# Cross-attention followed by a routed mixture-of-experts feed-forward with shared experts

A Trainium2 kernel in raw Bass, and a series of changes to it. Each change is traced through the code, then its result is given.

A software-pipelined loop over `i` from -5 to 41 (to 42 on ACT and DVE) carries 32 batches through attention: each step does a different stage for a different batch, with matmuls and transposes on PE, statistics and residual adds on DVE, and normalizations and copies on ACT. Every four batches form a group, eight groups in all; DVE ranks the routing scores, PE counts rows per expert in `count_rows`, DVE turns the counts into rows in `place`, and Pool sends the token rows out by indirect DMA. Shared-expert work for the first `FIRST` groups runs inside the loop; the expert tiles follow, and then the remaining groups, whose results are added into `X` and stored. The PSUM tensor `q_ps` is used in turn by the query matmuls, the logits matmuls and `COUNTS`. Counting semaphores such as `q_ready`, `lg_ready`, `off_done` and `off_ready` order the engines.

## The inputs

The reference program's inputs, by name, type and shape:

~~~text
x: float32 [32, 112, 256]
ctx_768: float32 [32, 375, 192]
L0_xattn_ln1_g: float32 [256]
L0_xattn_ln1_b: float32 [256]
L0_xattn_ln2_g: float32 [192]
L0_xattn_ln2_b: float32 [192]
L0_xattn_Wq: float32 [256, 256]
L0_xattn_bq: float32 [256]
L0_xattn_Wk: float32 [192, 256]
L0_xattn_bk: float32 [256]
L0_xattn_Wv: float32 [192, 256]
L0_xattn_bv: float32 [256]
L0_xattn_Wo: float32 [256, 256]
L0_xattn_bo: float32 [256]
L0_ffn_gate_w: float32 [8, 256]
L0_ffn_lb_bias: float32 [8]
L0_ffn_expert_gate_w: float32 [8, 128, 256]
L0_ffn_expert_up_w: float32 [8, 128, 256]
L0_ffn_expert_down_w: float32 [8, 256, 128]
L0_ffn_shared_gate_w: float32 [256, 256]
L0_ffn_shared_up_w: float32 [256, 256]
L0_ffn_shared_down_w: float32 [256, 256]
~~~

## The kernel

This version passes the check below. Parts that the changes do not touch are left out, as marked.

~~~python
from contextlib import ExitStack
import math
import concourse.bass as bass
from concourse import mybir
F32 = mybir.dt.float32
F32R = mybir.dt.float32r
BF16 = mybir.dt.bfloat16
I32 = mybir.dt.int32
ALU = mybir.AluOpType
ACT = mybir.ActivationFunctionType
AX = mybir.AxisListType
EPS = 1e-5
NOWHERE = float(2 ** 20)
GROUP = 4
TILE = 128
def attention_and_experts(nc, x, ctx_in, wq_t, wq, wk_t, wk, wv_t, wv, wo, g2_rows, columns, b2_columns,
                          bo, gate_w_t, lb_rows, gate_up_t, down_t, region_rows, expert_ids, tile_ids, tile_starts,
                          token_ids, row_ids,
                          expert_rows, token_rows, out):
    B, T, D = x.shape
    K, DC = ctx_in.shape[1:]
    KT = 3
    KP = K // KT
    DT = D // 128
    FA = DC + 2
    FH = FA // 2
    E = lb_rows.shape[1]
    UNITS = down_t.shape[1]
    SHARED = UNITS - E
    BLOCK = GROUP * T
    NB = B // GROUP
    R = B * T
    NT = tile_ids.shape[1]
    NK = tile_starts.shape[1]
    SW = token_rows.shape[1]
    SCALE = float(D) ** -0.5
    CHUNKS = 8
    CHUNK = gate_up_t.shape[1] // CHUNKS
    RING = 16
    PAIRS = NT // 2
    FIELD = 4
    GATE_UP = DT * 2 * 128
    FIRST = 4
    FETCHES = 5
    WEIGHTS_IN = 30
    FROM, UPTO = 16512, 229344
    STEPS = 31
    LAST = 42
    assert T * GROUP == BLOCK and KP * KT == K and B == 32
    x_rows = x.rearrange("b t d -> t b d")
    out_rows = out.rearrange("b t d -> t b d")
    ctx_rows = ctx_in.rearrange("b (p t) d -> p b t d", t=KT)
    top = ExitStack()
    with top:
        where = {}
        free = [FROM]
        def over(other, name, shape, dt=F32, skip=0):
            where[name] = where[other] + skip
            size = math.prod(shape[1:]) * (2 if dt is BF16 else 4)
            return nc.alloc_sbuf_tensor_at(name, shape, dt, offset=where[name]), where[name] + size
        def sb(name, shape, dt=F32):
            where[""] = free[0]
            tensor, end = over("", name, shape, dt)
            free[0] = -(-end // 32) * 32
            assert free[0] <= UPTO
            return tensor
        def ps(name, shape):
            return top.enter_context(nc.psum_tensor(name, shape, F32))
        def sem(name):
            return top.enter_context(nc.semaphore(name))
        def need(eng, s, n):
            if n > 0:
                eng.wait_ge(s, n)
        def valid(b):
            return 0 <= b < B
        def pair(p):
            return 0 <= p < PAIRS
        X = sb("x_sb", [T, B, D])
        XNT = sb("xn_t_all", [128, DT, B * T])
        GUH = sb("gate_up_hi", [128, 2 * DT * UNITS, 128], F32R)
        GUL = sb("gate_up_lo", [128, 2 * DT * UNITS, 128], F32R)
        ROUTE = sb("route", [T, 2, B, E])
        ID = sb("identity", [128, 128])
        ER = sb("region_first", [128, E])
        BEFORE = sb("before", [128, E, E])
        TOKEN = sb("token_ids_sb", [T, B])
        SLOT = sb("send_rows", [T, B, 2], I32)
        ONES = sb("ones", [T, 128])
        ONESB = sb("ones_bf", [T, T], BF16)
        TRIB = sb("earlier_bf", [T, T], BF16)
        TS = sb("tile_starts_sb", [128, NK])
        EI = sb("expert_ids_sb", [128, E])
        ROWI = sb("row_ids_sb", [128, 1])
        EX = sb("exp_minus", [T, GROUP, E])
        EX1 = sb("one_plus_exp", [T, GROUP, E])
        SC = sb("route_scores", [T, GROUP, E])
        GT = sb("greater", [T, GROUP, E, E])
        GE = sb("greater_equal", [T, GROUP, E, E])
        AHEAD = sb("is_ahead", [T, GROUP, E, E])
        RK = sb("rank", [T, GROUP, E])
        SELB = sb("selected_bf", [T, GROUP, E], BF16)
        BASE = sb("region_next", [T, E])
        ROWS = sb("region_rows_group", [T, GROUP, E])
        CH = sb("chosen_rows", [T, GROUP, E])
        CMAX = sb("chosen_max", [T, GROUP])
        CSUM = sb("chosen_sum", [T, GROUP])
        SS = sb("selected_scores", [T, GROUP, E])
        SM = sb("score_sum", [T, GROUP])
        SE = sb("score_sum_eps", [T, GROUP])
        SI = sb("score_sum_inv", [T, GROUP])
        COL = sb("columns_sb", [128, 5, DT])
        B2C = sb("b2_columns_sb", [DC // 2, 2])
        LBR = sb("lb_rows_sb", [T, E])
        GW = sb("gate_w_sb", [128, DT, E])
        G2 = sb("g2_sb", [128, DC])
        WKA = sb("wk_aug", [128, DT, FA])
        WVA = sb("wv_aug", [128, DT, FA])
        G1S = sb("g1_scaled", [128, DT])
        TQ = sb("q_bias", [128, DT])
        A = sb("a_sb", [128, DT, FA])
        C = sb("c_sb", [FH, 2])
        VO = sb("vo_sb", [FH, 2, D])
        HALF = sb("minus_half", [128, 5])
        STG = sb("stage", [128, 2, CHUNK])
        ST = sb("stats", [128, 5, 6])
        MV = sb("mean_var", [128, 4, 5, 2])
        VE = sb("var_eps", [128, 4, 5])
        RS = sb("rstd", [128, 4, 5])
        NM = sb("minus_mean_rstd", [128, 4, 5])
        NMAX = sb("minus_max", [T, 4])
        L = sb("row_sum", [T, 4])
        RL = sb("row_sum_inv", [T, 4])
        LG = sb("logits_sb", [T, GROUP, E])
        RAW = sb("ctx_raw", [KP, 4, KT, DC])
# ... lines 135 to 137 left out
        QT = sb("q_t", [FH, 2, 2, 2 * T])
        X2T = sb("ctx_norm_t", [FH, 2, 2, K])
        P = sb("probs", [T, 2, K])
        PT = sb("probs_t", [KP, 2, KT, T])
        CT = sb("context_t", [FH, 2, 2, T])
        XNS = sb("xn_t", [128, DT, BLOCK])
        SEND = sb("send", [128, RING, SW])
        WDH = sb("down_hi", [128, SHARED, D], F32R)
        WDL = sb("down_lo", [128, SHARED, D], F32R)
        XSH = sb("xn_hi", [128, 2, DT, BLOCK], F32R)
        XSL = sb("xn_lo", [128, 2, DT, BLOCK], F32R)
        HH0 = sb("hidden_hi", [128, 2, BLOCK], F32R)
        PART = sb("totals_parts", [T, 2, E])
        TOT = sb("totals", [128, 2, E])
        CNT = sb("counts", [128, E])
        INV = sb("counts_inv", [128, E])
        OF = sb("of_expert", [128, 3, E])
        TC = sb("tile_counts", [128, E])
        TE = sb("tile_end", [128, E])
        PAST = sb("past", [NT, E])
        TX = sb("tile_expert", [NT, 1])
        OH = sb("one_hot", [NT, E])
        OFT = sb("of_tile_parts", [NT, 3, E])
        MINE3 = sb("of_tile", [NT, 3])
        ROWF = sb("tile_row_f", [NT, 1])
        FROMF = sb("tile_from_f", [NT, 1])
        TILES = sb("tiles", [NT, 4])
        TROW = sb("tile_row", [1, NT], I32)
        TAB = sb("tile_table", [1, PAIRS + 4], I32)
        EVEN = sb("even_units", [1, PAIRS])
        PK = sb("tile_units", [1, PAIRS])
        TABF = sb("tile_table_f", [1, PAIRS + 4])
        DEST = sb("row_to", [128, 4, 2], I32)
        SECOND = sb("is_second", [128, 2, 2])
        DESTF = sb("row_to_f", [128, 2, 2])
        WQT, _ = over("xn_t", "wq_t_sb", [128, DT, D])
        WKT, _ = over("xn_t", "wk_t_sb", [128, DT, DC], skip=4 * DT * D)
        WVT, _ = over("x_norm_t", "wv_t_sb", [128, DT, DC])
        WQ, _ = over("stage", "wq_sb", [128, DT, D])
        WO, _ = over("stage", "wo_sb", [128, DT, D], skip=4 * CHUNK)
        WK, _ = over("x_norm", "wk_sb", [DC // 2, 2, D])
        WV, _ = over("x_norm", "wv_sb", [DC // 2, 2, D], skip=8 * D)
        SG, _ = over("stage", "silu", [128, 2, BLOCK])
        WDS, _ = over("stage", "down_shared", [128, SHARED, D])
# ... lines 182 to 188 left out
        def hh(n, u):
            return (HH0, HH1)[n % 2][:, u, :]
        def hl(n, u):
            return HL1[:, u, :] if n % 2 else (HL00, HL01)[u][:, :]
        EXPERT = E * D
        WDE, end = over("ctx_raw", "down_experts", [128, E, D])
        assert end + 12 * NT <= where["ctx_norm"]
        MINE, SKIP, WMT = (over("down_experts", name, [128, NT], skip=4 * EXPERT + 4 * a * NT)[0]
                           for a, name in enumerate(("tile_mine", "tile_skip", "tile_weight")))
        WDEH, _ = over("x_norm", "down_experts_hi", [128, E, D], F32R)
# ... lines 199 to 202 left out
        TSG, _ = over("xn_t", "tile_silu", [128, 2, 2, TILE])
        XT, _ = over("ctx_norm", "tile", [TILE, 4, 2, SW])
        XTH, _ = over("send", "tile_t_hi", [128, 2, 4 * TILE], F32R)
        XTL, _ = over("send", "tile_t_lo", [128, 2, 4 * TILE], F32R, 32 * TILE)
        YO, _ = over("send", "tile_out", [TILE, 2, 2, D], skip=64 * TILE)
        THH, _ = over("send", "tile_hidden_t_hi", [128, 2, 2 * TILE], F32R, 96 * TILE)
# ... lines 209 to 214 left out
        BACK = [over(*b)[0] for b in
# ... lines 216 to 225 left out
        LOGITS = 2 * 2 * T
        COUNTS = q_ps[0:T, 0:(GROUP + 1) * E]
        TOTALS = tr_ps[:, 0:2 * E]
        SPREAD = tr_ps[:, 0:4 * NT].rearrange("p (a n) -> p a n", n=NT)
# ... lines 230 to 296 left out
        rows_ready = sem("rows_ready")
        off_ready = sem("off_ready")
        choosing = sem("choosing")
        slot_ready = sem("slot_ready")
# ... lines 301 to 323 left out
        tthi_ready = sem("tile_t_hi_ready")
        ttlo_ready = sem("tile_t_lo_ready")
        tg_done = sem("tile_gate_up_done")
        tsilu_ready = sem("tile_silu_ready")
        th_ready = sem("tile_hidden_ready")
        tht_done = sem("tile_hidden_t_done")
        thhi_ready = sem("tile_hidden_hi_ready")
        thlo_ready = sem("tile_hidden_lo_ready")
        ty_done = sem("tile_out_done")
        ty_ready = sem("tile_out_ready")
        ty_sent = [sem(f"tile_out_sent{j}") for j in range(2)]
        second_ready = sem("second_ready")
        destf_ready = sem("destf_ready")
        dest_ready = sem("dest_ready")
        returned = [sem(f"returned{j}") for j in range(FETCHES)]
        added = sem("added_returned")
        stored = sem("stored")
        def routed(k, i):
            first = (10, 11, 12, 13)[k]
            s, late = divmod(i - first, GROUP)
            if late == 0 and 0 <= s < NB - 2:
                return [s]
            tail = {(0, 34): [NB - 2], (1, 34): [NB - 2], (2, 35): [NB - 2], (3, 36): [NB - 2],
                    (0, 38): [NB - 1], (1, 38): [NB - 1], (2, 38): [NB - 1], (3, 39): [NB - 1]}
            return tail.get((k, i), [])
        def counted(i):
            return sum(len(routed(3, j)) for j in range(-5, i))
        def sends(i):
            if i < 14:
                return []
            if i < 34:
                return [i - 14]
            return {34: [20, 21], 35: [22, 23], 37: [24, 25], 38: [26, 27], 40: [28, 29], 41: [30, 31]}.get(i, [])
        def half(i):
            k = i - STEPS
            return divmod(k, SHARED) if 0 <= k < SHARED * FIRST else None
        block = top.enter_context(nc.Block())
        N_SETUP = 14
        @block.sync
        def _(sp):
            two = lambda a: a.rearrange("(t p) n -> p t n", t=2)
            for dst, src in ((WKT[:, :, :], two(wk_t)), (G2[:, :], g2_rows), (COL[:, :, :], columns),
                             (WQ[:, :, :], two(wq)), (B2C[:, :], b2_columns), (WK[:, :, :], two(wk)),
                             (WV[:, :, :], two(wv))):
                sp.dma_start(dst, src).then_inc(setup_full, 16)
            sp.dma_start(X[:, 0:GROUP, :], x_rows[:, 0:GROUP, :]).then_inc(x_first, 16)
            for j in range(4):
                sp.dma_start(RAW[:, j, :, :], ctx_rows[:, j, :, :]).then_inc(raw_full[j], 16)
            sp.dma_start(X[:, GROUP:B, :], x_rows[:, GROUP:B, :]).then_inc(x_rest, 16)
            for dst, src in ((EI, expert_ids), (TS, tile_starts), (ROWI, row_ids)):
                sp.dma_start(dst[:, :], src).then_inc(consts_full, 16)
            sp.wait_ge(vo_ready, 2)
# ... lines 376 to 402 left out
            sp.wait_ge(ct_done, B)
            sp.wait_ge(d_done, FIRST)
            sp.wait_ge(table_ready, 3)
            def load(p):
                need(sp, tt_done, p - 3)
                need(sp, destf_ready, p - 3)
                for k in range(2):
                    row = sp.value_load(TROW[0:1, 2 * p + k:2 * p + k + 1], min_val=0, max_val=E * R - TILE)
                    sp.dma_start(XT[:, p % 4, k, :], token_rows[bass.ds(row, TILE), :])\
                        .then_inc(tile_full[p % 4], 16)
# ... lines 413 to 418 left out
            def fetch(n):
                need(sp, added, 2 * (n - FETCHES + 1))
                for w in range(2):
                    sp.dma_start(BACK[n % FETCHES][:, w, :, :], back[:, w, GROUP * n:GROUP * (n + 1), :])\
                        .then_inc(returned[n % FETCHES], 16)
            def store(n):
                sp.wait_ge(added, 2 * (n + 1))
                rows = slice(GROUP * n, GROUP * (n + 1))
                sp.dma_start(out_rows[:, rows, :], X[:, rows, :]).then_inc(stored, 16)
# ... lines 428 to 435 left out
        def _(pool):
# ... lines 437 to 450 left out
            def send(b):
                pool.wait_ge(slot_ready, 4 * (b // GROUP + 1))
                pool.wait_ge(xn_ready, b + 1)
                for k in range(2):
                    nc.gpsimd.indirect_dma_start(token_rows,
                                                 bass.IndirectOffsetOnAxis(ap=SLOT[:, b, k:k + 1], axis=0),
                                                 SEND[0:T, b % RING, :], None, bounds_check=E * R - 1,
                                                 oob_is_err=False).then_inc(sent[b % RING], 16)
            def lower(n):
                pool.wait_ge(xhi_ready, n + 1)
                need(pool, xlo_ready, n)
                nc.gpsimd.tensor_tensor(XSL[:, n % 2, :, :], XNT[:, :, n * BLOCK:(n + 1) * BLOCK],
                                        XSH[:, n % 2, :, :].bitcast(F32), ALU.subtract).then_inc(xlo_ready, 1)
            def step(i):
# ... lines 465 to 487 left out
                if i in (29, 30):
                    lower(i - 29)
            for i in range(-5, LAST):
                step(i)
            lower(FIRST)
            lower(FIRST + 1)
            def scatter(p):
                pool.wait_ge(ty_ready, 2 * (p + 1))
                pool.wait_ge(dest_ready, p + 1)
                for k in range(2):
                    nc.gpsimd.indirect_dma_start(
                        expert_rows, bass.IndirectOffsetOnAxis(ap=DEST[:, p % 4, k:k + 1], axis=0),
                        YO[:, p % 2, k, :], None, bounds_check=2 * R - 1, oob_is_err=False)\
                        .then_inc(ty_sent[p % 2], 16)
# ... lines 502 to 504 left out
        def _(dve):
# ... lines 506 to 514 left out
            def norms(i):
                m = (i + 1) % 4
                if valid(i + 4):
                    dve.wait_ge(raw_full[(i + 4) % 4], 16 * ((i + 4) // 4 + 1))
                    for t in range(KT):
                        nc.vector.bn_stats(ST[0:KP, t, :], RAW[:, (i + 4) % 4, t, :]).then_inc(ctx_stats, 1)
                if valid(i + 5):
                    dve.wait_ge(x_first if i + 5 < GROUP else x_rest, 16)
                    nc.vector.bn_stats(ST[0:T, 4, :], X[:, i + 5, :]).then_inc(x_stats, 1)
                if valid(i - 2):
                    dve.wait_ge(xmid_ready, i - 1)
                    nc.vector.bn_stats(ST[0:T, 3, :], X[:, i - 2, :]).then_inc(x2_stats, 1)
                if valid(i + 4):
                    dve.wait_ge(ctx_stats, KT * (i + 5))
                    for t in range(KT):
                        nc.vector.bn_aggr(MV[0:KP, m, t, :], ST[0:KP, t, :]).then_inc(ctx_mv, 1)
                if valid(i + 5):
                    dve.wait_ge(x_stats, i + 6)
                    nc.vector.bn_aggr(MV[0:T, m, 4, :], ST[0:T, 4, :]).then_inc(x_mv, 1)
                if valid(i - 2):
                    dve.wait_ge(x2_stats, i - 1)
                    nc.vector.bn_aggr(MV[0:T, m, 3, :], ST[0:T, 3, :]).then_inc(x2_mv, 1)
                if -4 <= i + 1 <= B + 2:
                    need(dve, ctx_mv, KT * min(i + 5, B))
                    need(dve, x_mv, min(i + 6, B))
                    need(dve, x2_mv, i - 1)
                    need(dve, rstd_ready, i + 2)
                    nc.vector.tensor_scalar(VE[:, m, 0:4], MV[:, m, 0:4, 1], EPS, None, ALU.add)\
                        .then_inc(var_ready, 1)
                    nc.vector.tensor_scalar(VE[:, m, 4:5], MV[:, m, 4:5, 1], 1.0 + EPS, EPS * EPS, ALU.mult,
                                            ALU.add).then_inc(var_ready, 1)
            def score(s):
                dve.wait_ge(negexp_ready, s + 1)
                nc.vector.tensor_scalar(EX1[:, :, :], EX[:, :, :], 1.0, None, ALU.add).then_inc(denominator, 1)
                dve.wait_ge(denominator, s + 1)
                need(dve, ranked, s)
                nc.vector.reciprocal(SC[:, :, :], EX1[:, :, :]).then_inc(scored, 1)
                dve.wait_ge(scored, s + 1)
                of_j = SC[:, :, :].unsqueeze(2).broadcast_to([T, GROUP, E, E])
                of_e = SC[:, :, :].unsqueeze(3).broadcast_to([T, GROUP, E, E])
                nc.vector.tensor_tensor(GT[:, :, :, :], of_j, of_e, ALU.is_gt).then_inc(compared, 1)
                nc.vector.tensor_tensor(GE[:, :, :, :], of_j, of_e, ALU.is_ge).then_inc(compared, 1)
            def rank(s):
                dve.wait_ge(compared, 2 * s + 2)
                nc.vector.tensor_tensor(AHEAD[:, :, :, :], GE[:, :, :, :],
                                        BEFORE[0:T, :, :].unsqueeze(1).broadcast_to([T, GROUP, E, E]),
                                        ALU.mult).then_inc(ranking, 1)
                dve.wait_ge(ranking, 2 * s + 1)
                nc.vector.tensor_tensor(GE[:, :, :, :], GT[:, :, :, :], AHEAD[:, :, :, :], ALU.max)\
                    .then_inc(ranking, 1)
                dve.wait_ge(ranking, 2 * s + 2)
                nc.vector.tensor_reduce(RK[:, :, :], GE[:, :, :, :], AX.X, ALU.add).then_inc(ranked, 1)
# ... lines 567 to 585 left out
            def place(s):
                dve.wait_ge(off_done, s + 1)
                need(dve, off_ready, s)
                blk = slice(s * GROUP, (s + 1) * GROUP)
                ring = slice(GROUP * s % RING, GROUP * s % RING + GROUP)
# ... lines 591 to 594 left out
                nc.vector.tensor_tensor(BASE[:, :], COUNTS[:, GROUP * E:(GROUP + 1) * E], BASE[:, :], ALU.add)\
                    .then_inc(off_ready, 1)
                nc.vector.tensor_tensor(CH[:, :, :], ROWS[:, :, :], ROUTE[:, 1, blk, :], ALU.mult)\
                    .then_inc(choosing, 1)
# ... lines 599 to 612 left out
            def hidden(n, u):
                q = SHARED * n + u
                dve.wait_ge(u_done, q + 1)
                dve.wait_ge(silu_ready, q + 1)
                need(dve, hlo_ready, q - 1)
                need(dve, hhi_ready, q - 1)
                nc.vector.tensor_tensor(HF[:, u, :], u_ps[u][:, 0:BLOCK], SG[:, u, :], ALU.mult).then_inc(h_ready, 1)
            def hidden_lower(n, u):
                q = SHARED * n + u
                dve.wait_ge(hhi_ready, q + 1)
                need(dve, d_done, n - 1)
                if n == 0:
                    dve.wait_ge(o_done, B)
                if n == 1:
                    dve.wait_ge(ct_done, B)
                nc.vector.tensor_tensor(hl(n, u), HF[:, u, :], hh(n, u).bitcast(F32), ALU.subtract)\
                    .then_inc(hlo_ready, 1)
            def lower(n):
                dve.wait_ge(xhi_ready, n + 1)
                dve.wait_ge(xlo_ready, n)
                nc.vector.tensor_tensor(XSL[:, n % 2, :, :], XNT[:, :, n * BLOCK:(n + 1) * BLOCK],
                                        XSH[:, n % 2, :, :].bitcast(F32), ALU.subtract).then_inc(xlo_ready, 1)
            def finish(n):
                dve.wait_ge(d_done, n + 1)
                for j in range(2):
                    rows = slice(GROUP * n + 2 * j, GROUP * n + 2 * j + 2)
                    nc.vector.tensor_tensor(X[:, rows, :], d_ps[j][0:T, :].rearrange("p (a d) -> p a d", d=D),
                                            X[:, rows, :], ALU.add).then_inc(fin_ready, 1)
            def add_returned(n):
                dve.wait_ge(fin_ready, 2 * (n + 1))
                dve.wait_ge(returned[n % FETCHES], 32 * (n // FETCHES + 1))
                rows = slice(GROUP * n, GROUP * (n + 1))
                for w in range(2):
                    need(dve, added, 2 * n + w)
                    nc.vector.tensor_tensor(X[:, rows, :], BACK[n % FETCHES][:, w, :, :], X[:, rows, :], ALU.add)\
                        .then_inc(added, 1)
            def step(i):
# ... lines 650 to 665 left out
                if -4 <= i <= B + 2:
                    dve.wait_ge(rstd_ready, i + 5)
                    need(dve, n1_ready, min(i + 1, B))
                    need(dve, xn_ready, min(i - 6, B))
                    need(dve, ctx_ready, KT * min(i, B))
                    nc.vector.scalar_tensor_tensor(out=NM[:, i % 4, :], in0=MV[:, i % 4, :, 0], scalar=-1.0,
                                                   in1=RS[:, i % 4, :], op0=ALU.mult, op1=ALU.mult)\
                        .then_inc(nm_ready, 1)
                if valid(i):
                    dve.wait_ge(pt_done, i + 1)
                    need(dve, ct_done, i - 1)
                    nc.vector.tensor_copy(PT[:, i % 2, :, :].rearrange("p a b -> p (a b)"), pt_ps[0:KP, 0:KT * T])\
                        .then_inc(pt_ready, 1)
                if valid(i - 2):
                    b = i - 2
                    dve.wait_ge(inv_ready, b + 1)
                    dve.wait_ge(o_done, b + 1)
                    nc.vector.scalar_tensor_tensor(out=X[:, b, :], in0=o_ps[0:T, 0:D],
                                                   scalar=RL[:, b % 4:b % 4 + 1], in1=X[:, b, :],
                                                   op0=ALU.mult, op1=ALU.add).then_inc(xmid_ready, 1)
                if half(i - 2):
                    hidden_lower(*half(i - 2))
                if half(i - 1):
                    hidden(*half(i - 1))
                norms(i)
                if i in (34, 36):
                    lower((34, 36).index(i) + 2)
                for s in routed(0, i):
                    score(s)
                for s in routed(1, i):
                    rank(s)
                for s in routed(2, i):
                    route(s)
                for s in routed(3, i):
                    place(s)
                if i == CHUNKS + 3:
                    dve.wait_ge(dhi_ready, 1)
                    nc.vector.tensor_tensor(WDL[:, :, :], WDS[:, :, :], WDH[:, :, :].bitcast(F32), ALU.subtract)\
                        .then_inc(dlo_ready, 1)
                if i == 33:
                    dve.wait_ge(dhi_ready, 2)
                    nc.vector.tensor_tensor(WDEL[:, :, :], WDE[:, :, :], WDEH[:, :, :].bitcast(F32), ALU.subtract).then_inc(dlo_ready, 1)
                n, odd = divmod(i - STEPS - 4, SHARED)
                if odd == 0 and 0 <= n < FIRST:
                    finish(n)
            dve.wait_ge(setup_full, 16 * N_SETUP)
            g2b = G2[:, :].unsqueeze(1).broadcast_to([128, DT, DC])
            nc.vector.tensor_tensor(WKA[:, :, 0:DC], WKT[:, :, :], g2b, ALU.mult).then_inc(aug_done, 1)
            nc.vector.tensor_tensor(WVA[:, :, 0:DC], WVT[:, :, :], g2b, ALU.mult).then_inc(aug_done, 1)
            nc.vector.tensor_scalar(G1S[:, :], COL[:, 0, :], SCALE, None, ALU.mult).then_inc(aug_done, 1)
            nc.vector.tensor_copy(BASE[:, :], ER[0:T, :]).then_inc(base_ready, 1)
            dve.wait_ge(bias_done, 1)
# ... lines 718 to 853 left out
            back = 0
            for n in range(FIRST, NB):
                hidden(n, 0)
                if n > FIRST:
                    hidden_lower(n - 1, 1)
                hidden(n, 1)
                hidden_lower(n, 0)
                if n + 2 < NB:
                    lower(n + 2)
                if n > FIRST:
                    finish(n - 1)
                for _ in range(2):
# ... lines 866 to 874 left out
        def _(act):
            def halves(n):
                need(act, g_done, 2 * (n - 1))
                need(act, u_done, 2 * (n - 1))
                act.wait_ge(xnt_ready, 2 * GROUP * (n + 1))
                nc.scalar.activation(XSH[:, n % 2, :, :], XNT[:, :, n * BLOCK:(n + 1) * BLOCK], ACT.Copy)\
                    .then_inc(xhi_ready, 1)
            def silu(n, u):
                q = SHARED * n + u
                act.wait_ge(g_done, q + 1)
                need(act, h_ready, q - 1)
                nc.scalar.activation(SG[:, u, :], g_ps[:, u, 0:BLOCK], ACT.Silu).then_inc(silu_ready, 1)
            def hidden_upper(n, u):
                q = SHARED * n + u
                act.wait_ge(h_ready, q + 1)
                need(act, d_done, n - 1)
                if n == 1:
                    act.wait_ge(ct_done, B)
                nc.scalar.activation(hh(n, u), HF[:, u, :], ACT.Copy).then_inc(hhi_ready, 1)
            def step(i):
# ... lines 895 to 947 left out
                        act.wait_ge(zeroed, 16 * E)
                    need(act, sent[b % RING], 32 * (b // RING))
                    nc.scalar.activation(SEND[0:T, b % RING, 0:D], X[:, b, :], ACT.Identity,
                                         bias=NM[0:T, j, 3:4], scale=RS[0:T, j, 3:4]).then_inc(xn_ready, 1)
                if 0 <= i < CHUNKS:
                    act.wait_ge(stage_full[i % 2], 16 * (i // 2 + 1))
                    n = CHUNK // 128
                    nc.scalar.activation(GUH[:, i * n:(i + 1) * n, :],
                                         STG[:, i % 2, :].rearrange("p (a b) -> p a b", b=128), ACT.Copy)\
                        .then_inc(whi_ready, 1)
                if valid(i - 1):
                    b = i - 1
                    act.wait_ge(ct_done, b + 1)
                    need(act, o_done, b - 1)
                    nc.scalar.activation(CT[:, b % 2, :, :].rearrange("p a b -> p (a b)"), ct_ps[0:FH, 0:2 * T],
                                         ACT.Copy).then_inc(ct_ready, 1)
                if i == CHUNKS + 3:
                    act.wait_ge(shared_full, 16)
                    nc.scalar.activation(WDH[:, :, :], WDS[:, :, :], ACT.Copy).then_inc(dhi_ready, 1)
                if i == 33:
                    act.wait_ge(down_full, 16)
                    act.wait_ge(pt_done, B)
                    act.wait_ge(s_done, B)
                    act.wait_ge(q_done, B // 2)
                    nc.scalar.activation(WDEH[:, :, :], WDE[:, :, :], ACT.Copy).then_inc(dhi_ready, 1)
                if i in (28, 29, 33, 35):
                    halves((28, 29, 33, 35).index(i))
            two = lambda a: a.rearrange("(t p) n -> p t n", t=2)
            for dst, src in ((WVT[:, :, :], two(wv_t)), (WQT[:, :, :], two(wq_t)), (WO[:, :, :], two(wo)),
                             (LBR[:, :], lb_rows), (GW[:, :, :], two(gate_w_t)), (ER[:, :], region_rows),
                             (TOKEN[:, :], token_ids)):
                act.dma_start(dst, src).then_inc(setup_full, 16)
            act.wait_ge(bias_done, 1)
            for i in range(-5, LAST + 1):
                step(i)
            halves(FIRST)
            halves(FIRST + 1)
            act.wait_ge(table_ready, 3)
            act.wait_ge(lg_done, B // 2)
            for j in range(RING):
                act.wait_ge(sent[j], 32 * B // RING)
            def tile_step(i):
                if pair(i):
                    act.wait_ge(tt_done, i + 1)
                    need(act, tg_done, i - 1)
                    nc.scalar.activation(XTH[:, i % 2, :], d_ps[i % 2][:, :], ACT.Copy).then_inc(tthi_ready, 1)
                if pair(i - 3):
                    p = i - 3
                    act.wait_ge(tht_done, p + 1)
                    need(act, ty_done, p - 1)
                    nc.scalar.activation(THH[:, p % 2, :], ht_ps[p % 2][:, 0:2 * TILE], ACT.Copy)\
                        .then_inc(thhi_ready, 1)
# ... lines 1000 to 1013 left out
            for i in range(PAIRS + 4):
                tile_step(i)
            for n in range(FIRST, NB):
                silu(n, 0)
                if n > FIRST:
                    hidden_upper(n - 1, 1)
                silu(n, 1)
                hidden_upper(n, 0)
                if n + 2 < NB:
                    halves(n + 2)
            hidden_upper(NB - 1, 1)
        @block.tensor
        def _(pe):
# ... lines 1027 to 1054 left out
            def count_rows():
                for to in range(GROUP + 1):
                    parts = [(ONESB, jj) for jj in range(to)] + [(TRIB, to)] * (to < GROUP)
                    for k, (w, jj) in enumerate(parts):
                        last = nc.tensor.matmul(COUNTS[:, to * E:(to + 1) * E], w[:, :], SELB[:, jj, :],
                                                start=k == 0, stop=k == len(parts) - 1)
                return last
            def gate_up(n, u):
                q = SHARED * n + u
# ... lines 1064 to 1097 left out
            def step(i):
# ... lines 1099 to 1104 left out
                                                       N1[:, (i + 2 + jj) % 4, kt * 128:(kt + 1) * 128], ID[0:T, 0:T])
                    last.then_inc(x1t_done, 1)
                if valid(i + 1):
                    b = i + 1
                    pe.wait_ge(x2t_ready, b + 1)
                    pe.wait_ge(q_ready, 2 * (b // 2 + 1))
                    need(pe, exp_ready, b)
                    for h in range(2):
                        last = nc.tensor.matmul(s_ps[0:T, 0:K], QT[:, (b // 2) % 2, h, (b % 2) * T:(b % 2 + 1) * T],
                                                X2T[:, b % 2, h, :], start=h == 0, stop=h == 1)
                    last.then_inc(s_done, 1)
                if valid(i + 2):
                    b = i + 2
                    pe.wait_ge(ctx_ready, KT * (b + 1))
                    need(pe, x2t_ready, b)
                    for h in range(2):
                        for t in range(KT):
                            last = nc.tensor.transpose(x2t_ps[0:FH, h, t * KP:(t + 1) * KP],
                                                       X2N[:, b % 4, t, h * FH:(h + 1) * FH], ID[0:KP, 0:KP])
                    last.then_inc(x2t_done, 1)
                if i % 2 == 0 and valid(i + 2):
                    p = (i + 2) // 2
                    pe.wait_ge(x1t_ready, p + 1)
                    need(pe, q_ready, 2 * p)
                    need(pe, lg_ready, (i - 8) // 2 + 1)
                    need(pe, off_ready, counted(i))
                    for h in range(2):
                        for kt in range(DT):
                            last = nc.tensor.matmul(q_ps[0:FH, h * 2 * T:(h + 1) * 2 * T],
                                                    A[:, kt, h * FH:(h + 1) * FH], X1T[:, kt, :],
                                                    start=kt == 0, stop=kt == DT - 1)
                    last.then_inc(q_done, 1)
                if valid(i - 4):
                    b = i - 4
                    pe.wait_ge(xn_ready, b + 1)
                    need(pe, xnt_ready, 2 * b)
                    if i % 2 == 0:
                        need(pe, x1t_ready, min((i + 2) // 2 + 1, B // 2))
                    for kt in range(DT):
                        last = nc.tensor.transpose(tr_ps[:, kt * T:(kt + 1) * T],
                                                   SEND[0:T, b % RING, kt * 128:(kt + 1) * 128], ID[0:T, 0:T])
                    last.then_inc(xnt_done, 1)
                if valid(i):
                    pe.wait_ge(exp_ready, i + 1)
                    need(pe, pt_ready, i)
                    for t in range(KT):
                        last = nc.tensor.transpose(pt_ps[0:KP, t * T:(t + 1) * T],
                                                   P[:, i % 2, t * KP:(t + 1) * KP], ID[0:T, 0:T])
                    last.then_inc(pt_done, 1)
                if valid(i - 1):
                    b = i - 1
                    pe.wait_ge(pt_ready, b + 1)
                    need(pe, ct_ready, b)
                    for h in range(2):
                        for t in range(KT):
                            last = nc.tensor.matmul(ct_ps[0:FH, h * T:(h + 1) * T],
                                                    X2N[:, b % 4, t, h * FH:(h + 1) * FH], PT[:, b % 2, t, :],
                                                    start=t == 0, stop=t == KT - 1)
                    last.then_inc(ct_done, 1)
                if valid(i - 2):
                    b = i - 2
                    pe.wait_ge(ct_ready, b + 1)
                    need(pe, xmid_ready, b)
                    if b == 0:
                        pe.wait_ge(bo_full, 16)
                    for h in range(2):
                        last = nc.tensor.matmul(o_ps[0:T, 0:D], CT[:, b % 2, h, :], VO[:, h, :],
                                                start=h == 0, stop=h == 1)
                    last.then_inc(o_done, 1)
                if i % 2 == 1 and valid(i - 7):
                    p = (i - 7) // 2
                    pe.wait_ge(xnt_ready, 2 * (i - 5))
                    need(pe, q_ready, 2 * min((i + 1) // 2 + 1, B // 2))
                    need(pe, lg_ready, p)
                    need(pe, off_ready, counted(i))
                    for jj in range(2):
                        b = i - 7 + jj
                        for kt in range(DT):
                            last = nc.tensor.matmul(q_ps[0:T, LOGITS + jj * E:LOGITS + (jj + 1) * E],
                                                    XNS[:, kt, (b % 4) * T:(b % 4 + 1) * T], GW[:, kt, :],
                                                    start=kt == 0, stop=kt == DT - 1)
                    last.then_inc(lg_done, 1)
                for s in routed(3, i):
                    pe.wait_ge(route_ready, 4 * s + 1)
                    need(pe, q_ready, 2 * min((i + 1) // 2 + 1, B // 2))
                    need(pe, off_ready, s)
                    need(pe, lg_ready, min((i - 7 + (i % 2 == 0)) // 2, B // 2))
                    count_rows().then_inc(off_done, 1)
                if i == 39:
                    pe.wait_ge(part_ready, 1)
                    pe.wait_ge(xnt_ready, 2 * B)
                    nc.tensor.matmul(TOTALS, ONES[:, :], PART[:, :, :].rearrange("p w e -> p (w e)"),
                                     start=True, stop=True).then_inc(tot_done, 1)
                if i == 41:
                    pe.wait_ge(diag_ready, 1)
                    pe.wait_ge(tot_ready, 1)
                    nc.tensor.matmul(tr_ps[:, 0:4 * NT], ONES[0:NT, :], DIAG[:, :, :].rearrange("p a n -> p (a n)"),
                                     start=True, stop=True).then_inc(spread_done, 1)
                if half(i):
                    n, u = half(i)
                    gate_up(n, u)
                    if u == 1 and n > 0:
                        down(n - 1)
                if i == STEPS + SHARED * FIRST + 1:
                    down(FIRST - 1)
            for i in range(-5, LAST):
                step(i)
            gu_hi, gu_lo = (w.rearrange("p a n -> p (a n)") for w in (GUH[:, :, :], GUL[:, :, :]))
            wd_hi, wd_lo = (w.rearrange("p a n -> p (a n)") for w in (WDEH[:, :, :], WDEL[:, :, :]))
            def offset(table, field, size):
                shift = field * FIELD + (GATE_UP.bit_length() - size.bit_length())
                return nc.s_assert_within((table >> shift if shift else table) & (15 * size), 0,
                                          (UNITS - 1) * size if field < 2 else (E - 1) * size,
                                          skip_runtime_bounds_check_because="the table is made of units")
            def tile_step(i, table):
# ... lines 1220 to 1256 left out
                if pair(i - 4):
# ... lines 1258 to 1269 left out
                    last.then_inc(ty_done, 1)
                return following
            pe.wait_ge(fin_ready, 2 * FIRST)
            pe.wait_ge(off_ready, NB)
            pe.wait_ge(tot_ready, 1)
            pe.wait_ge(h_ready, SHARED * FIRST)
            pe.wait_ge(table_ready, 3)
            table = None
# ... lines 1278 to 1280 left out
            pe.wait_ge(ty_ready, 2 * PAIRS)
            for n in range(FIRST, NB):
                gate_up(n, 0)
                if n > FIRST:
                    down(n - 1)
                gate_up(n, 1)
            down(NB - 1)
def kernel(x, ctx_768, L0_xattn_ln1_g, L0_xattn_ln1_b, L0_xattn_ln2_g, L0_xattn_ln2_b, L0_xattn_Wq, L0_xattn_bq,
# ... lines 1289 to 1295 left out
    T = x.shape[1]
    E = L0_ffn_lb_bias.shape[0]
# ... lines 1298 to 1300 left out
    cols = lambda v: a(v).reshape(2, 128).T
    halves = lambda w: a(w).reshape(-1, 128, a(w).shape[-1])
    gate = np.concatenate([halves(L0_ffn_shared_gate_w), a(L0_ffn_expert_gate_w)])
    up = np.concatenate([halves(L0_ffn_shared_up_w), a(L0_ffn_expert_up_w)])
    gate_up = np.stack([gate, up], axis=1).reshape(-1, 2, 128, 2, 128).transpose(4, 0, 3, 1, 2).reshape(128, -1)
    shared_down = a(L0_ffn_shared_down_w).T.reshape(2, 128, -1)
# ... lines 1307 to 1326 left out
    for name, v in ins.items():
        v = np.ascontiguousarray(v)
        arrays[f"in_{name}"] = v
        args[name] = nc.dram_tensor(f"in_{name}", v.shape, mybir.dt.from_np(v.dtype), kind="ExternalInput").ap()
    out = nc.dram_tensor("out_0", x.shape, F32, kind="ExternalOutput").ap()
    token_rows = nc.dram_tensor("token_rows", [E * tokens, x.shape[2] + 2], F32, kind="Internal").ap()
    expert_rows = nc.dram_tensor("expert_rows", [2 * tokens, x.shape[2]], F32, kind="Internal").ap()
    attention_and_experts(nc, **args, expert_rows=expert_rows, token_rows=token_rows, out=out)
    r = run_bass_kernel_spmd(nc, [arrays], core_ids=[0])
    return r.results[0]["out_0"]
~~~

## The check

Each version is built for the chip and then run in the instruction-level simulator with its race detector on. The run must end, and the outputs must be finite and agree with the reference within bounds. A version can fail by a data race (a PSUM bank conflict among them), a semaphore race, a deadlock, NaN or inf, wrong values, a read of memory that it has not written, or a refusal by the build. The simulator fills memory that was never written with NaN and refuses most reads of bytes that still belong to an earlier tile.

## Change 1, to the kernel above

~~~diff
--- before.py
+++ after.py
@@ -346,8 +346,6 @@
             tail = {(0, 34): [NB - 2], (1, 34): [NB - 2], (2, 35): [NB - 2], (3, 36): [NB - 2],
                     (0, 38): [NB - 1], (1, 38): [NB - 1], (2, 38): [NB - 1], (3, 39): [NB - 1]}
             return tail.get((k, i), [])
-        def counted(i):
-            return sum(len(routed(3, j)) for j in range(-5, i))
         def sends(i):
             if i < 14:
                 return []
@@ -1127,7 +1125,7 @@
                     pe.wait_ge(x1t_ready, p + 1)
                     need(pe, q_ready, 2 * p)
                     need(pe, lg_ready, (i - 8) // 2 + 1)
-                    need(pe, off_ready, counted(i))
+                    need(pe, off_ready, (i - 10) // 4)
                     for h in range(2):
                         for kt in range(DT):
                             last = nc.tensor.matmul(q_ps[0:FH, h * 2 * T:(h + 1) * 2 * T],
@@ -1176,7 +1174,7 @@
                     pe.wait_ge(xnt_ready, 2 * (i - 5))
                     need(pe, q_ready, 2 * min((i + 1) // 2 + 1, B // 2))
                     need(pe, lg_ready, p)
-                    need(pe, off_ready, counted(i))
+                    need(pe, off_ready, (i - 10) // 4)
                     for jj in range(2):
                         b = i - 7 + jj
                         for kt in range(DT):
~~~

The change deletes `counted` and makes both PE waits on `off_ready`, for the query and logits matmuls, use `(i - 10) // 4`. Two things are to be checked: whether `(i - 10) // 4` covers every earlier `count_rows` at each query step up to `i = 28`, and whether `place(6)` has finished reading `COUNTS` before the logits matmuls of `i = 37` write `q_ps`.

`routed(3, i)` names groups 0 to 5 at `i` = 13, 17, 21, 25, 29 and 33, group 6 at 36 and group 7 at 39, and PE runs `count_rows` once for each. Query matmuls run at even `i` from -2 to 28. There `(i - 10) // 4` is 0 or less through 12, then 1 at 14 and 16, 2 at 18 and 20, 3 at 22 and 24, 4 at 26 and 28. `need` skips 0 and less, and the positive values equal the earlier `count_rows` calls, so this place holds.

`COUNTS` and the logits, from column `LOGITS`, are slices of `q_ps` in rows `0:T`. At `i = 36` PE passes `need(pe, off_ready, s)` with `s` = 6 and counts group 6. `place(6)` then reads `COUNTS` on DVE, and its add into `BASE` raises `off_ready` to 7.

At `i = 37` the formula gives 27 // 4 = 6, which PE already had before that count. `q_ready` 32 and `lg_ready` 15 were demanded there too; `xnt_ready` 64 concerns `tr_ps`. PE's logits write can meet DVE's read. The Trainium skill's PSUM page guards bank and quadrant, so separate columns do not prevent the race.

Verdict: it fails with a data race.

Result: the version failed with a data race.

~~~text
PsumBankConflict: PSUM bank conflict (core 0): PE WRITE(q_ps) and the earlier DVE READ(q_ps) both use PSUM bank 7, partitions 0-31, and nothing orders them: the earlier instruction is DVE instruction #768 and engine PE is only synchronized with DVE instructions through #764. Two engines may not access one 2048-byte PSUM bank within the same 32-partition quadrant at the same time, reads included and whether or not their bytes overlap (here partitions 0-111 on DVE and 0-111 on PE): the bank is one single-ported RAM per partition and the hardware does not arbitrate. On trn2 the NEFF runs to completion and NRT reports TRAINIUM_NC_ERROR_TYPE_PSUM_COLLISION (NRT_EXEC_COMPLETED_WITH_ERR, code 1004), a colliding read can return corrupted data and a colliding Activation or DVE write is mostly dropped; measured for every pairing of a PE write, an Activation read or write and a DVE read or write in one block, clean across quadrants and across banks. Order the two with a semaphore wait, or put them on different banks. (neuron-cc's scheduler fences such pairs, in a pass concourse does not run; Tile serializes the accesses to each PSUM bank.)
[cut]
~~~

## Change 2, to the kernel above

This one passes the check and is taken as given; a later change starts from it.

~~~diff
--- before.py
+++ after.py
@@ -40,7 +40,7 @@
     PAIRS = NT // 2
     FIELD = 4
     GATE_UP = DT * 2 * 128
-    FIRST = 4
+    FIRST = 3
     FETCHES = 5
     WEIGHTS_IN = 30
     FROM, UPTO = 16512, 229344
@@ -688,8 +688,8 @@
                 if half(i - 1):
                     hidden(*half(i - 1))
                 norms(i)
-                if i in (34, 36):
-                    lower((34, 36).index(i) + 2)
+                if i == 34:
+                    lower(2)
                 for s in routed(0, i):
                     score(s)
                 for s in routed(1, i):
@@ -970,8 +970,8 @@
                     act.wait_ge(s_done, B)
                     act.wait_ge(q_done, B // 2)
                     nc.scalar.activation(WDEH[:, :, :], WDE[:, :, :], ACT.Copy).then_inc(dhi_ready, 1)
-                if i in (28, 29, 33, 35):
-                    halves((28, 29, 33, 35).index(i))
+                if i in (28, 29, 33):
+                    halves((28, 29, 33).index(i))
             two = lambda a: a.rearrange("(t p) n -> p t n", t=2)
             for dst, src in ((WVT[:, :, :], two(wv_t)), (WQT[:, :, :], two(wq_t)), (WO[:, :, :], two(wo)),
                              (LBR[:, :], lb_rows), (GW[:, :, :], two(gate_w_t)), (ER[:, :], region_rows),
~~~

## Change 3, to the kernel above

~~~diff
--- before.py
+++ after.py
@@ -1127,7 +1127,7 @@
                     pe.wait_ge(x1t_ready, p + 1)
                     need(pe, q_ready, 2 * p)
                     need(pe, lg_ready, (i - 8) // 2 + 1)
-                    need(pe, off_ready, counted(i))
+                    need(pe, off_ready, (i - 10) // 4)
                     for h in range(2):
                         for kt in range(DT):
                             last = nc.tensor.matmul(q_ps[0:FH, h * 2 * T:(h + 1) * 2 * T],
~~~

The change replaces `counted(i)` with `(i - 10) // 4` in the `off_ready` wait before the query matmuls, leaving the logits wait alone. Two things are to be checked: whether the two expressions demand the same count at every even `i` with `valid(i + 2)`, and whether `place` has finished reading `COUNTS` each time those matmuls overwrite `q_ps`.

The query matmuls run at even `i` with `i + 2` from 0 to 31, so `i` = -2 to 28. `routed(3, i)` is non-empty at 13, 17, 21, 25, 29, 33, 36 and 39. `counted(i)` is therefore 0 through 12, 1 at 14 and 16, 2 at 18 and 20, 3 at 22 and 24, and 4 at 26 and 28. `(i - 10) // 4` runs from -3 to -1 through 8, is 0 at 10 and 12, and then gives the same 1, 2, 3 and 4. `need` issues a wait only when `n > 0`, so the waits are equal at all sixteen steps.

`COUNTS` is written by `count_rows` on PE and read by `place(s)` on DVE, which first waits for `off_done` at `s + 1`. Its add of `COUNTS` into `BASE` carries `.then_inc(off_ready, 1)`, which fires when that read completes. At `i = 14` the last count is group 0 from step 13, and the wait is 1. At `i = 28` it is group 3 from step 25, and the wait is 4. Each overwrite of `q_ps` follows the read. The logits wait still uses `counted(i)`, which is 7 at `i = 37`.

Verdict: it passes the check.

Result: the version passed the check.

## Change 4, on top of change 2

~~~diff
--- before.py
+++ after.py
@@ -1127,7 +1127,7 @@
                     pe.wait_ge(x1t_ready, p + 1)
                     need(pe, q_ready, 2 * p)
                     need(pe, lg_ready, (i - 8) // 2 + 1)
-                    need(pe, off_ready, counted(i))
+                    need(pe, off_ready, (i - 10) // 4)
                     for h in range(2):
                         for kt in range(DT):
                             last = nc.tensor.matmul(q_ps[0:FH, h * 2 * T:(h + 1) * 2 * T],
~~~

The change computes the `off_ready` count awaited before the query matmuls as `(i - 10) // 4` instead of `counted(i)`, with `FIRST` at 3. Two things are to be checked: whether steps before the first `count_rows` yield a count that `need` skips, and whether from then to `i = 28` the formula follows the groups that `routed(3, i)` schedules.

The first group that `routed(3, i)` returns is `[0]` at `i = 13`. Query matmuls start at `i = -2` and run at even steps. Floor division gives -3 at -2 and 0, -2 at 2 and 4, -1 at 6 and 8, and 0 at 10 and 12. `need` calls `wait_ge` only under `n > 0`, so these eight steps issue no `off_ready` wait, and before step 13 PE has put no counts into `q_ps` for DVE to read.

From there groups 1, 2 and 3 are counted at 17, 21 and 25, and group 4 at 29, after the last query step. The formula gives 1 at 14 and 16, 2 at 18 and 20, 3 at 22 and 24, and 4 at 26 and 28: one more than the latest group counted. `place(s)` raises `off_ready` from `s` to `s + 1` on the add that reads `COUNTS`, so that count means group `s` has been read.

`routed` uses `NB` and `GROUP`, not `FIRST`, so 3 in place of 4 leaves these steps unmoved. Every wait equals that of the version it starts from.

Verdict: it passes the check.

Result: the version passed the check.
